# A change to a kernel

A Trainium2 kernel in raw Bass. Each change is traced through the code before it is run; then its result is given, and at the end why.

## The inputs

The reference program's inputs, by name, type and shape:

~~~text
L0_attn_resid: float32 [4, 1024, 256]
L0_attn_norm_w: float32 [256]
L0_attn_skip_w: float32 [512, 256]
L0_attn_in_w: float32 [512, 256]
L0_attn_conv_w: float32 [512, 4]
L0_attn_conv_b: float32 [512]
L0_attn_wd1: float32 [128, 512]
L0_attn_wd2: float32 [512, 128]
L0_attn_wd2_b: float32 [512]
L0_attn_wB: float32 [16, 512]
L0_attn_wC: float32 [16, 512]
L0_attn_A_log: float32 [512, 16]
L0_attn_W_D: float32 [512]
L0_attn_out_w: float32 [256, 512]
L0_ffn_Wr: float32 [256, 8]
L0_ffn_W1: float32 [8, 256, 512]
L0_ffn_V1: float32 [8, 256, 512]
L0_ffn_W2: float32 [8, 512, 256]
~~~

## The kernel

This version passes the check below. Parts that the changes do not touch are left out, as marked.

~~~python
import concourse.bass as bass
from concourse import mybir
from contextlib import ExitStack
F32 = mybir.dt.float32
I32 = mybir.dt.int32
ALU = mybir.AluOpType
ACT = mybir.ActivationFunctionType
AX = mybir.AxisListType
P = 128
BATCH, SEQ, D = 4, 1024, 256
E, N, R, TAPS = 512, 16, 128, 4
EXPERTS, FF, TOPK = 8, 512, 2
EPS = 1e-5
TOKENS = BATCH * SEQ
KD, KE = D // P, E // P
CH = 256
SUB = CH // P
CHUNKS = TOKENS // CH
CPB = SEQ // CH
# ... lines 20 to 35 stand in the diff
O_PIECES = [("O2", 0), ("O2", 1), ("O1",), ("O3", 0), ("O3", 1)]
O_PLACES = {
    1: [0, 0, 3, 6, 10],
    14: [1, 1, 3, 17, 18],
    15: [3, 8, 9, 11, 12],
# ... lines 41 to 60 stand in the diff
    at = [[] for _ in range(2 * N)]
    def put(table, kinds, chunk):
        for place, kind in zip(table.get(c, table["other"]), kinds):
            at[place].append((kind + (chunk,)) if len(kind) > 1 else (kind[0], 0, chunk))
    if c >= 1:
        put(O_PLACES, O_PIECES, c - 1)
    if c + 1 < CHUNKS:
        put(B_PLACES, B_PIECES, c + 1)
    places = F_PLACES[c if c in F_PLACES else {5: "five", 6: "six"}[FFN_TILES[c]]]
    if c == 0:
        work = [("R", i) for i in range(TT // 2 + 2)]
    elif c == 1:
        work = [("M", r) for r in range(ROUNDS)] + [("MF",), ("FB", -1)]
    elif c <= LAST_FFN:
        first = sum(FFN_TILES[k] for k in FFN_TILES if k < c)
        work = [(kind, first + k) for k in range(FFN_TILES[c]) for kind in ("FA", "FB", "FC")]
    else:
        work = [("FA", JT), ("FC", JT), ("CP", 0), ("LL",), ("CP", 1)]
    assert len(work) == len(places)
    for place, piece in zip(places, work):
        at[place].append(piece)
# ... lines 82 to 96 stand in the diff
    return c % CPB < CPB - 1
def carry_copies(w):
    return sum(carried(2 * k // (2 * N)) for k in range(w // 2 + 1)) if w >= 0 else 0
LATER = {
    "PE": {"M": 3, "B5": 3},
# ... lines 102 to 108 stand in the diff
    at = [[] for _ in every]
    for g, place in enumerate(every):
        for piece in place:
            at[min(g + LATER[engine].get(piece[0], 0), len(at) - 1)].append(piece)
    return at
def epilogue():
    last = CHUNKS - 1
    return [("O1", 0, last), ("O3", 0, last), ("O3", 1, last)]
def banks_of(piece):
    kind = piece[0]
    if kind == "B2" or kind == "O2":
        return ["G"] if piece[1] == 0 else ["V"]
    if kind == "O3" or kind == "B4":
        return ["H"] if piece[1] == 0 else ["V"]
    if kind == "FA":
        return (["H"] if piece[1] < JT else []) + (["G"] if piece[1] > 0 else [])
    if kind == "FB":
        return (["V"] if piece[1] >= 0 else []) + (["X"] if piece[1] + 1 < JT else [])
    if kind == "FC":
# ... lines 128 to 134 stand in the diff
def count_uses():
    order = list(prologue())
    for c in range(CHUNKS):
        for place in pieces(c):
            order += place
    order += epilogue()
    uses, count = {}, {"H": 0, "V": 0, "X": 0, "G": 0}
    for piece in order:
# ... lines 143 to 146 left out
    for place in places_of("POOL"):
        for piece in place:
# ... lines 149 to 151 left out
def mamba_moe(nc, x, norm_w, skip_wT, in_wT, conv_w, conv_b, wd1T, wd2T, wd2_b, wBCT, A_log, W_D, out_wT,
# ... lines 153 to 155 left out
    with ctx:
        def sb(name, shape, dt=F32):
            return ctx.enter_context(nc.sbuf_tensor(name, shape, dt))
        def sem(name):
            return ctx.enter_context(nc.semaphore(name))
# ... lines 161 to 170 left out
        wd1 = sb("wd1", [P, KE, R])
        wd2 = sb("wd2", [P, E])
        wbc = sb("wbc", [P, KE, 2 * N])
        outw = sb("outw", [P, KE, D])
        wrt = sb("wrt", [P, KD, EXPERTS])
        cw = sb("cw", [P, KE, TAPS])
        cb = sb("cb", [P, KE])
        db = sb("db", [P, KE])
        Am = sb("Am", [P, KE, N])
        WD = sb("WD", [P, KE])
        nw = sb("nw", [P, KD])
        idn = sb("idn", [P, P])
# ... lines 183 to 194 stand in the diff
        meta = sb("meta", [P, JT])
        idx = sb("idx", [P, JT], I32)
        whole = sb("whole", [P, TOPK * TT], I32)
        te = sb("te", [1, JT], I32)
        xch = sb("xch", [P, 2, SUB, D])
        rnT = sb("rnT", [P, 2, KD, CH])
        xin = sb("xin", [P, KE, TAPS - 1 + CH])
        dg = sb("dg", [P, KE, P])
        tap = sb("tap", [P, TAPS - 1, CH])
        tqO = sb("tqO", [P, 2, 2, CH])
        x2 = sb("x2", [P, 2, KE, CH])
        delta = sb("delta", [P, 2, KE, CH])
        yT = sb("yT", [P, SUB, E])
        y1 = sb("y1", [P, KE, CH])
        dtT = sb("dtT", [P, CH])
# ... lines 210 to 219 left out
        tok, th, vs, gT, xT = (scr[:, i:j] for i, j in zip(cuts, cuts[1:]))
        tok = tok.rearrange("p (i d) -> p i d", d=D)
        xT = xT.rearrange("p (i k t) -> p i k t", i=2, k=KD)
        resid = [th.rearrange("p (i d) -> p i d", d=D), vs.rearrange("p (i d) -> p i d", d=D)]
        last = th.rearrange("p (i d) -> p i d", d=D)
        empty = gT[:, 0:D]
        brow = tap[0:2 * N, 0, :]
        xall = w1[:, :].rearrange("p (t d) -> p t d", t=TT)
# ... lines 228 to 240 left out
        yps = ctx.enter_context(nc.psum_tensor("yps", [P, SUB, 2 * P], F32))
        bank = {b: ctx.enter_context(nc.psum_tensor(f"bank{b}", [P, 512], F32)) for b in "HVXG"}
# ... lines 243 to 257 left out
        stat = sem("stat")
        sact = sem("sact")
        full = {b: sem("full_" + b) for b in "HVXG"}
        free = {b: sem("free_" + b) for b in "HVXG"}
        z_done = sem("z_done")
# ... lines 263 to 282 left out
        brow_w = sem("brow_w")
# ... lines 284 to 291 left out
        xn_r = sem("xn_r")
# ... lines 293 to 299 left out
        def at_least(eng, s, value):
            if value > 0:
                eng.wait_ge(s, value)
        def wait_full(eng, b, piece):
            at_least(eng, full[b], USES[b, piece] + 1)
        def wait_free(eng, b, piece):
            at_least(eng, free[b], USES[b, piece])
        def wait_taken(eng, b, piece):
            at_least(eng, free[b], USES[b, piece] + 1)
        def wait_added(eng, piece):
            at_least(eng, added, 16 * ADDS[piece])
        def wait_landed(eng, piece):
            at_least(eng, added, 16 * (ADDS[piece] + 1))
        def wait_residual(eng):
            for i in range(2):
                eng.wait_ge(res_out[i], 16 * TT // 4)
        def wait_rows(eng):
            eng.wait_ge(xt_zero, 16)
# ... lines 318 to 324 stand in the diff
        def add_delta(eng, ops, c):
            eng.wait_ge(spx, 6 * c + 6)
            wait_taken(eng, "V", ("B4", 1, c))
            ops.tensor_tensor(delta[:, c % 2, :, :], delta[:, c % 2, :, :], y1[:, :, :], ALU.add).then_inc(dlt, 1)
        FIRST_LOADS, SMALL_LOADS, LATE_LOADS = 5, 7, 5
        @block.sync
        def _(sp):
            def load_quarter(t):
                sp.dma_start(xall[:, t:t + 8, :], x_rows[t * P:(t + 8) * P, :].rearrange("(t p) d -> p t d", p=P)).then_inc(ld_x[t // 8], 16)
            def load_chunk(c):
                if c >= 2:
                    wait_full(sp, "G", ("B1", 0, c - 2))
                sp.dma_start(xch[:, c % 2, :, :], x_rows[c * CH:(c + 1) * CH, :].rearrange("(s p) d -> p s d", p=P)).then_inc(ld_xch[c % 2], 16)
            def load_rows(k):
                c, q, n = unit(2 * k)
                if k >= ROW_PAIRS:
                    sp.wait_ge(s_part, 2 * (k - ROW_PAIRS) + 2)
                if q == 0 and n == 0:
                    sp.wait_ge(brow_w, 32 * (c + 1))
                sp.dma_start(bcr[:, k % ROW_PAIRS * 2:k % ROW_PAIRS * 2 + 2, :],
                             brow_d[N * c + n:N * c + n + 2, :].unsqueeze(0).to_broadcast([P, 2, 2 * CH])).then_inc(ld_bc[k % ROW_PAIRS], 16)
            def do(piece):
# ... lines 347 to 353 stand in the diff
                        sp.dma_start(brow_d[N * c:N * (c + 1), k * CH:(k + 1) * CH], tap[N * k:N * (k + 1), 0, :]).then_inc(brow_w, 16)
                    if c == 0:
                        load_rows(0)
                        load_rows(1)
                elif kind == "O3":
                    s, c = piece[1], piece[2]
# ... lines 360 to 363 left out
                elif kind == "R" and piece[1] < TT // 2:
# ... lines 365 to 368 left out
                    sp.wait_ge(xn_r, 2 * (i + 1))
                    sp.dma_start(xt[2 * i * P:2 * (i + 1) * P, :].rearrange("(s p) d -> p s d", p=P),
                                 tok[:, 2 * i % 4:2 * i % 4 + 2, :]).then_inc(xt_out[i % 2], 16)
                    sp.wait_ge(res_set, 2 * (i + 1))
                    sp.dma_start(acc[2 * i * P:2 * (i + 1) * P, :].rearrange("(s p) d -> p s d", p=P),
                                 resid[i % 2]).then_inc(res_out[i % 2], 16)
                elif kind == "R" and piece[1] == TT // 2:
                    sp.dma_start(v1[:, :].rearrange("p (e k f) -> p e k f", e=EXPERTS, k=KD), V1.rearrange("e (k p) f -> p e k f", p=P)).then_inc(ld_v1, 16)
                    sp.wait_ge(xn_r, TT)
# ... lines 378 to 382 left out
                elif kind == "CP":
                    t0, t1 = ((0, TT - 2 * SUB), (TT - 2 * SUB, TT - SUB))[piece[1]]
# ... lines 385 to 400 left out
            ):
                for dst, src in loads:
                    sp.dma_start(dst, src).then_inc(done, 16)
            for t in range(0, TT, 8):
                load_quarter(t)
            for dst, src in [(wrt[:, :, :], Wr.rearrange("(k p) e -> p k e", p=P)),
# ... lines 407 to 409 left out
                sp.dma_start(dst, src).then_inc(ld_late, 16)
            for piece in prologue():
                do(piece)
            at = places_of("SP")
            for w in range(UNITS):
                if w % 2 == 0 and w // 2 + 2 < UNITS // 2:
                    load_rows(w // 2 + 2)
                for piece in at[w]:
                    do(piece)
            for piece in epilogue():
                do(piece)
            sp.wait_ge(o_out, 16 * 4)
        @block.scalar
        def _(act):
            act.dma_start(idn[:, :], ident).then_inc(ld_first, 16)
# ... lines 425 to 434 stand in the diff
                c, q, n = unit(w)
                if q == 0 and n == 0:
                    act.wait_ge(dlt, c + 1)
                at_least(act, s_scan, 2 * (w - EXP_SLOTS) + 2)
                for i in range(2):
                    e = 2 * q + i
                    nc.scalar.activation(aexp[:, w % EXP_SLOTS, i, :], delta[:, c % 2, e, :], ACT.Exp,
                                         scale=Am[:, e, n:n + 1]).then_inc(s_a, 1)
            def fill_ups(w):
# ... lines 444 to 446 left out
                at_least(act, s_b, w)
                nc.scalar.activation(ups[:, :, :], x2[:, c % 2, 2 * q:2 * q + 2, :], ACT.Copy).then_inc(xps, 1)
            def take_sum(w):
                c, q, n = unit(w)
                act.wait_ge(s_sum, w + 1)
                if c >= 1:
                    wait_full(act, "V", ("O1", 0, c - 1))
# ... lines 454 to 466 stand in the diff
                    for k in range(KD):
                        ins = nc.scalar.activation(rnT[:, c % 2, k, :], bank["G"][:, k * CH:(k + 1) * CH], ACT.Identity,
                                                   scale=nw[:, k:k + 1])
                    ins.then_inc(free["G"], 1)
                elif kind == "B2":
                    q, c = piece[1], piece[2]
                    b = "G" if q == 0 else "V"
                    at_least(act, conv, KE * c)
                    if q == 0:
# ... lines 476 to 481 left out
                        nc.scalar.activation(xin[:, :, 0:TAPS - 1], src, ACT.Copy).then_inc(halo, 1)
                    act.wait_ge(halo, c + 1)
                    wait_full(act, b, piece)
                    nc.scalar.activation(xin[:, 2 * q:2 * q + 2, TAPS - 1:], bank[b][:, :].rearrange("p (k t) -> p k t", k=2),
                                         ACT.Copy).then_inc(free[b], 1)
                elif kind == "CV" and piece[2] not in DVE_CONV:
                    e, c = piece[1], piece[2]
                    act.wait_ge(conv, KE * c + e)
                    wait_taken(act, "G" if e < 2 else "V", ("B2", e // 2, c))
                    if e == 0 and c >= 2:
                        wait_x2_read(act, c)
                    at_least(act, brow_w, 32 * c)
                    nc.scalar.activation(x2[:, c % 2, e, :], xin[:, e, 0:CH], ACT.Identity, bias=cb[:, e:e + 1], scale=cw[:, e, 0:1])
                    for w in range(1, TAPS):
                        ins = nc.scalar.activation(tap[:, w - 1, :], xin[:, e, w:w + CH], ACT.Copy, scale=cw[:, e, w:w + 1])
                    ins.then_inc(cva, 1)
                elif kind == "X2":
                    c = piece[2]
                    act.wait_ge(conv, KE * (c + 1))
                    nc.scalar.activation(x2[:, c % 2, :, :], x2[:, c % 2, :, :], ACT.Silu).then_inc(x2r, 1)
# ... lines 502 to 513 stand in the diff
                    if c >= 1:
                        at_least(act, dlt, c)
                    if c >= 2:
                        wait_full(act, "V", ("O3", 1, c - 2))
                        act.wait_ge(uu, 2 * (c - 1))
                    wait_full(act, b, piece)
                    for i in range(2):
                        e = 2 * q + i
                        nc.scalar.activation(y1[:, e, :], bank[b][:, i * CH:(i + 1) * CH], ACT.Abs,
                                             bias=db[:, e:e + 1]).then_inc(spx, 1)
                        ins = nc.scalar.activation(delta[:, c % 2, e, :], bank[b][:, i * CH:(i + 1) * CH], ACT.Relu,
                                                   bias=db[:, e:e + 1])
                    ins.then_inc(free[b], 1)
                elif kind == "SP":
                    step, c = piece[1], piece[2]
                    if step == 0:
                        act.wait_ge(spx, 6 * c + 4)
                        nc.scalar.activation(y1[:, :, :], y1[:, :, :], ACT.Exp, scale=-1.0).then_inc(spx, 1)
                    else:
                        act.wait_ge(spx, 6 * c + 5)
                        nc.scalar.activation(y1[:, :, :], y1[:, :, :], ACT.Ln, bias=1.0).then_inc(spx, 1)
                elif kind == "O2":
# ... lines 536 to 538 left out
                    if c >= 1:
                        wait_taken(act, "HV"[q], ("O1", 0, c - 1))
                    nc.scalar.activation(tqO[:, q, :, :], bank[b][:, :].rearrange("p (k t) -> p k t", k=2),
                                         ACT.Silu).then_inc(free[b], 1)
                elif kind == "O3":
# ... lines 544 to 546 left out
                    if c < CHUNKS - 1:
                        wait_full(act, b, piece)
                        if c > 0:
                            wait_landed(act, ("O3", 1, c - 1))
                        nc.scalar.activation(mst[:, s, :], bank[b][:, 0:D], ACT.Copy).then_inc(free[b], 1)
                elif kind == "R":
                    i = piece[1]
                    if i < TT // 2:
                        if i >= 2:
# ... lines 556 to 563 stand in the diff
                            at_least(act, lgt, t - 1)
                            nc.scalar.activation(xT[:, k, :, :], bank["HV"[k]][:, 0:D].rearrange("p (k t) -> p k t", k=KD),
                                                 ACT.Copy).then_inc(free["HV"[k]], 1)
                elif kind == "RA":
                    act.wait_ge(stat, STAT_LOGITS)
                    nc.scalar.activation(rt[:, 1], rt[:, 0], ACT.Exp).then_inc(sact, 1)
                elif kind == "FA":
                    j = piece[1]
                    if j < JT:
                        wait_full(act, "H", piece)
                        if j > 0:
                            wait_taken(act, "V", ("FB", j - 1))
                        nc.scalar.activation(th, bank["H"][:, :], ACT.Tanh, scale=0.5).then_inc(s_th, 1)
                    if j > 0:
                        wait_full(act, "G", piece)
                        if j > 1:
                            wait_full(act, "X", ("FC", j - 1))
                        nc.scalar.activation(gT, bank["G"][:, :], ACT.Copy).then_inc(free["G"], 1)
                elif kind == "FB":
                    j = piece[1]
                    if j + 1 < JT:
                        wait_full(act, "X", piece)
                        nc.scalar.activation(xT[:, (j + 1) % 2, :, :], bank["X"][:, 0:D].rearrange("p (k t) -> p k t", k=KD),
                                             ACT.Copy).then_inc(free["X"], 1)
                elif kind == "FC" and piece[1] > 0:
# ... lines 589 to 592 left out
                        wait_rows(act)
                    if j >= 2:
                        wait_landed(act, ("FC", j - 1))
                    nc.scalar.activation(tok[:, 2 + j % 2, :], bank["X"][:, 0:D], ACT.Identity,
                                         scale=meta[:, j:j + 1]).then_inc(free["X"], 1)
            for piece in prologue():
# ... lines 599 to 607 stand in the diff
                exps(w)
            at = places_of("ACT")
            for w in range(UNITS):
                if w + EXP_AHEAD < UNITS:
                    exps(w + EXP_AHEAD)
                if (w + 2) % N == 0 and w + 2 < UNITS:
                    fill_ups(w + 2)
                if w >= SUM_LAG and (w - SUM_LAG) % N == N - 1:
                    take_sum(w - SUM_LAG)
                for piece in at[w]:
# ... lines 618 to 622 left out
        def _(pool):
# ... lines 624 to 631 left out
            for e in range(KE):
                nc.gpsimd.tensor_scalar(dg[:, e, :], idn[:, :], WD[:, e:e + 1], None, ALU.mult).then_inc(dg_set, 1)
            pool.wait_ge(aprep, 1)
            nc.gpsimd.tensor_scalar(Am[:, :, :], Am[:, :, :], -1.0, 1.0, ALU.mult, ALU.mult).then_inc(wprep, 1)
            def parts(w):
                pool.wait_ge(s_scan, 2 * w + 2)
                at_least(pool, s_sum, w - PART_SLOTS + 1)
                nc.gpsimd.tensor_tensor(part[:, w % PART_SLOTS, :, :], hb[:, w % STATE_SLOTS, :, :],
                                        bcr[:, w % (2 * ROW_PAIRS), CH:2 * CH].unsqueeze(1).to_broadcast([P, 2, CH]),
                                        ALU.mult).then_inc(s_part, 1)
            def gather(j):
                if j >= 2:
                    wait_full(pool, "X", ("FB", j - 3))
                nc.gpsimd.indirect_dma_start(out=tok[:, j % 2, :], out_offset=None, in_=xt,
                                             in_offset=bass.IndirectOffsetOnAxis(ap=idx[:, j:j + 1], axis=0)).then_inc(ld_xs[j % 2], 16)
            def do(piece):
                kind = piece[0]
                if kind == "R" and piece[1] < TT // 2:
                    i = piece[1]
                    if i == 0:
                        pool.wait_ge(stat, STAT_LN[1])
                        for k in range(TT // 8):
                            pool.wait_ge(ld_x[k], 16)
# ... lines 655 to 661 stand in the diff
                    k = KE * (c - len([k for k in DVE_CONV if k < c])) + e
                    pool.wait_ge(cva, k + 1)
                    nc.gpsimd.tensor_tensor(x2[:, c % 2, e, :], x2[:, c % 2, e, :], tap[:, 0, :], ALU.add).then_inc(cvs, 1)
                    nc.gpsimd.tensor_tensor(tap[:, 1, :], tap[:, 1, :], tap[:, 2, :], ALU.add).then_inc(cvs, 1)
                    pool.wait_ge(cvs, 2 * k + 2)
                    nc.gpsimd.tensor_tensor(x2[:, c % 2, e, :], x2[:, c % 2, e, :], tap[:, 1, :], ALU.add).then_inc(conv, 1)
                elif kind == "DL" and piece[2] not in DVE_DELTA:
                    add_delta(pool, nc.gpsimd, piece[2])
                elif kind == "M":
                    r = piece[1]
                    at = slice(r * ROUND, (r + 1) * ROUND)
                    which, whose = vals[r % 2][:, :, JT:2 * JT], vals[r % 2][:, :, 0:JT]
                    pool.wait_ge(val_set, 3 * r + 1)
                    nc.gpsimd.tensor_tensor(whose, which, back[:, at].unsqueeze(2).to_broadcast([P, ROUND, JT]), ALU.mult).then_inc(val_set, 1)
                    pool.wait_ge(val_set, 3 * r + 2)
                    nc.gpsimd.tensor_tensor(which, which, score[:, at].unsqueeze(2).to_broadcast([P, ROUND, JT]), ALU.mult).then_inc(val_set, 1)
# ... lines 678 to 704 left out
            at = places_of("POOL")
# ... lines 706 to 715 left out
        def _(pe):
            pe.wait_ge(ld_first, 16 * FIRST_LOADS)
            def sum_parts(w):
# ... lines 719 to 722 left out
                for s in range(SUB):
                    for i in range(2):
                        mm = pe.matmul(yps[:, s, i * P:(i + 1) * P], part[:, w % PART_SLOTS, i, s * P:(s + 1) * P], idn[:, :],
                                       start=(n == 0 and s == 0 and i == 0), stop=(n == N - 1 and s == SUB - 1 and i == 1),
                                       is_transpose=True, skip_group_check=True)
                mm.then_inc(s_sum, 1)
            def do(piece):
                kind = piece[0]
                if kind == "B1":
                    c = piece[2]
                    wait_free(pe, "G", piece)
                    for s in range(SUB):
                        pe.wait_ge(z_done, SUB * c + s + 1)
                        for k in range(KD):
                            mm = pe.transpose(bank["G"][:, k * CH + s * P:k * CH + (s + 1) * P],
                                              xch[:, c % 2, s, k * P:(k + 1) * P], idn[:, :])
                    mm.then_inc(full["G"], 1)
                elif kind == "B2" or kind == "O2":
# ... lines 741 to 744 left out
                    wait_taken(pe, "G", ("B1", 0, c))
                    for i in range(2):
                        e = 2 * q + i
                        for k in range(KD):
                            mm = pe.matmul(bank[b][:, i * CH:(i + 1) * CH], w[:, k, e * P:(e + 1) * P],
                                           rnT[:, c % 2, k, :], start=(k == 0), stop=(k == KD - 1))
                    mm.then_inc(full[b], 1)
                elif kind == "B3":
                    c = piece[2]
                    wait_free(pe, "G", piece)
                    pe.wait_ge(x2r, c + 1)
# ... lines 756 to 764 stand in the diff
                    q, c = piece[1], piece[2]
                    b = "HV"[q]
                    wait_taken(pe, "G", ("B3", 0, c))
                    wait_free(pe, b, piece)
                    for i in range(2):
                        e = 2 * q + i
                        mm = pe.matmul(bank[b][:, i * CH:(i + 1) * CH], wd2[:, e * P:(e + 1) * P], dtT[:, :],
                                       start=True, stop=True)
                    mm.then_inc(full[b], 1)
                elif kind == "O1":
                    c = piece[2]
                    pe.wait_ge(dg_set, KE)
                    pe.wait_ge(y_taken, 2 * (c + 1))
                    for q, b in enumerate("HV"):
# ... lines 779 to 782 left out
                        for s in range(SUB):
                            for i in range(2):
                                e = 2 * q + i
                                mm = pe.matmul(bank[b][:, i * CH + s * P:i * CH + (s + 1) * P], yT[:, s, e * P:(e + 1) * P], idn[:, :],
                                               start=False, stop=(s == SUB - 1 and i == 1), is_transpose=True, skip_group_check=True)
                        mm.then_inc(full[b], 1)
                elif kind == "O3":
# ... lines 790 to 792 left out
                    wait_taken(pe, "H", ("O1", 0, c))
# ... lines 794 to 796 left out
                    for k in range(KE):
                        mm = pe.matmul(bank[b][:, 0:D], y1[:, k, s * P:(s + 1) * P], outw[:, k, :],
                                       start=(k == 0), stop=(k == KE - 1))
                    mm.then_inc(full[b], 1)
                elif kind == "R":
# ... lines 802 to 804 left out
                    if i >= 2:
                        for k, t in enumerate((2 * i - 4, 2 * i - 3)):
                            wait_taken(pe, "HV"[k], ("R", i - 1))
                            for kd in range(KD):
                                mm = pe.matmul(bank["X"][:, t * EXPERTS:(t + 1) * EXPERTS], xT[:, k, kd, :], wrt[:, kd, :],
                                               start=(kd == 0), stop=(kd == KD - 1))
                            mm.then_inc(lgt, 1)
                    if 1 <= i <= TT // 2:
                        for k, t in enumerate((2 * i - 2, 2 * i - 1)):
                            wait_free(pe, "HV"[k], piece)
                            pe.wait_ge(xn_r, t + 1)
                            for kd in range(KD):
                                mm = pe.transpose(bank["HV"[k]][:, kd * P:(kd + 1) * P], tok[:, t % 4, kd * P:(kd + 1) * P], idn[:, :])
# ... lines 818 to 824 left out
                elif kind == "M":
# ... lines 826 to 828 left out
                    for k in range(ROUND):
                        mm = pe.matmul(bank["X"][:, 0:2 * JT], hot[r % 2][:, k, :], vals[r % 2][:, k, :],
                                       start=(r == 0 and k == 0), stop=(r == ROUNDS - 1 and k == ROUND - 1))
                    mm.then_inc(placed if r < ROUNDS - 1 else full["X"], 1)
                elif kind == "FA":
                    j = piece[1]
                    if j < JT:
# ... lines 836 to 841 left out
                        for k in range(KD):
                            mm = pe.matmul(bank["H"][:, :], xT[:, j % 2, k, :], w1[:, bass.ds(col + k * FF, FF)],
                                           start=(k == 0), stop=(k == KD - 1))
                        mm.then_inc(full["H"], 1)
                    if j > 0:
                        wait_free(pe, "G", piece)
                        wait_taken(pe, "V", ("FB", j - 1))
                        for k in range(FF // P):
                            mm = pe.transpose(bank["G"][:, k * P:(k + 1) * P], vs[:, k * P:(k + 1) * P], idn[:, :])
                        mm.then_inc(full["G"], 1)
                elif kind == "FB":
                    j = piece[1]
                    if j + 1 < JT:
# ... lines 855 to 858 left out
                        for k in range(KD):
                            mm = pe.transpose(bank["X"][:, k * P:(k + 1) * P], tok[:, (j + 1) % 2, k * P:(k + 1) * P], idn[:, :])
                        mm.then_inc(full["X"], 1)
                    if j >= 0:
# ... lines 863 to 865 left out
                        for k in range(KD):
                            mm = pe.matmul(bank["V"][:, :], xT[:, j % 2, k, :], v1[:, bass.ds(columns[j] + k * FF, FF)],
                                           start=(k == 0), stop=(k == KD - 1))
                        mm.then_inc(full["V"], 1)
                elif kind == "FC" and piece[1] > 0:
                    j = piece[1] - 1
                    wait_taken(pe, "G", ("FA", j + 1))
# ... lines 873 to 875 left out
                    for k in range(FF // P):
                        mm = pe.matmul(bank["X"][:, 0:D], gT[:, k * P:(k + 1) * P], w2[:, bass.ds(columns[j] + k * D, D)],
                                       start=(k == 0), stop=(k == FF // P - 1))
                    mm.then_inc(full["X"], 1)
# ... lines 880 to 882 left out
            at = places_of("PE")
            for w in range(UNITS):
                if w >= SUM_LAG:
                    sum_parts(w - SUM_LAG)
                for piece in at[w]:
# ... lines 888 to 892 left out
        @block.vector
        def _(dve):
            done = [0]
            def link(ins):
                done[0] += 1
                ins.then_inc(stat, 1)
# ... lines 899 to 905 stand in the diff
                        dve.wait_ge(ld_xch[0], 16)
                    elif t == t0 or t % 8 == 0:
                        dve.wait_ge(ld_x[t // 8], 16)
                    at_least(dve, bst, 2 * t - 2)
# ... lines 910 to 939 stand in the diff
                    dve.wait_ge(dlt, c + 1)
                dve.wait_ge(xps, w // N + 1)
                v.tensor_tensor(ups[:, :, :], ups[:, :, :], delta[:, c % 2, 2 * q:2 * q + 2, :], ALU.mult).then_inc(uu, 1)
            def products(w):
                dve.wait_ge(uu, w // N + 1)
                dve.wait_ge(ld_bc[w // 2 % ROW_PAIRS], 16 * (w // 2 // ROW_PAIRS + 1))
                at_least(dve, s_scan, 2 * (w - 2) + 2)
                v.tensor_tensor(bps[w % 2][:, :, :], ups[:, :, :],
                                bcr[:, w % (2 * ROW_PAIRS), 0:CH].unsqueeze(1).to_broadcast([P, 2, CH]), ALU.mult).then_inc(s_b, 1)
# ... lines 949 to 954 left out
            def scan(w, i):
                c, q, n = unit(w)
                if i == 0:
# ... lines 958 to 960 left out
                    if c % CPB > 0:
                        dve.wait_ge(s_cc, carry_copies(w - 2 * N))
                dve.wait_ge(s_a, 2 * w + i + 1)
                first = 0.0 if c % CPB == 0 else carry[:, q, n, i:i + 1]
                v.tensor_tensor_scan(hb[:, w % STATE_SLOTS, i, :], aexp[:, w % EXP_SLOTS, i, :], bps[w % 2][:, i, :],
                                     first, ALU.mult, ALU.add).then_inc(s_scan, 1)
# ... lines 967 to 970 left out
            def wide(a):
                return a.unsqueeze(2).to_broadcast([P, TT, EXPERTS])
            def router_logits():
                dve.wait_ge(lgt, TT)
                link(v.tensor_copy(lg, bank["X"][:, 0:TT * EXPERTS].rearrange("p (t e) -> p t e", t=TT)))
                link(v.tensor_reduce(m1, lg, AX.X, ALU.max))
# ... lines 977 to 983 stand in the diff
            def router_pick(src, m, oh):
                eid = csts[:, 0:TT * EXPERTS].rearrange("p (t e) -> p t e", t=TT)
                link(v.tensor_reduce(m, src, AX.X, ALU.min))
                link(v.tensor_tensor(eq, src, wide(m), ALU.is_equal))
                link(v.scalar_tensor_tensor(out=cand.rearrange("p t e -> p (t e)"), in0=eq.rearrange("p t e -> p (t e)"), scalar=-100.0,
                                            in1=eid.rearrange("p t e -> p (t e)"), op0=ALU.mult, op1=ALU.add))
                link(v.tensor_reduce(id1, cand, AX.X, ALU.min))
                link(v.tensor_tensor(oh, cand, wide(id1), ALU.is_equal))
            def router_others():
                link(v.scalar_tensor_tensor(out=gt2.rearrange("p t e -> p (t e)"), in0=oh1.rearrange("p t e -> p (t e)"), scalar=2.0,
                                            in1=gt.rearrange("p t e -> p (t e)"), op0=ALU.mult, op1=ALU.add))
# ... lines 995 to 1002 left out
            def router_counts():
                steps128 = csts[:, TT * EXPERTS:TT * EXPERTS + TT]
                wait_full(dve, "H", ("RP",))
                wait_full(dve, "V", ("RP",))
                v.tensor_copy(tot, bank["V"][:, 0:TT * EXPERTS].rearrange("p (t e) -> p t e", t=TT)).then_inc(free["V"], 1)
                wait_taken(dve, "V", ("RP",))
# ... lines 1009 to 1019 left out
                v.tensor_tensor(slot, inc, bank["H"][:, 0:TT * EXPERTS].rearrange("p (t e) -> p t e", t=TT), ALU.add).then_inc(free["H"], 1)
# ... lines 1021 to 1047 left out
            def value_rows(r):
                if r >= 2:
                    dve.wait_ge(placed, r - 1)
                at = slice(r * ROUND, (r + 1) * ROUND)
                tiles = csts[:, TT * EXPERTS + TT:TT * EXPERTS + TT + JT].unsqueeze(1).to_broadcast([P, ROUND, JT])
                at_least(dve, val_set, 3 * r)
                v.tensor_tensor(vals[r % 2][:, :, JT:2 * JT], tiles, tile[:, at].unsqueeze(2).to_broadcast([P, ROUND, JT]), ALU.is_equal).then_inc(val_set, 1)
                if r == 0:
                    dve.wait_ge(ones_set, 2)
                v.tensor_tensor(hot[r % 2], steps.unsqueeze(1).to_broadcast([P, ROUND, P]),
                                lane[:, at].unsqueeze(2).to_broadcast([P, ROUND, P]), ALU.is_equal).then_inc(hot_set, 1)
            def do(piece):
                kind = piece[0]
                if kind in ("CV", "CW") and piece[2] in DVE_CONV:
                    e, c = piece[1], piece[2]
                    first = 3 * (KE * len([k for k in DVE_CONV if k < c]) + e)
                    if kind == "CV":
                        wait_taken(dve, "G" if e < 2 else "V", ("B2", e // 2, c))
                        if e == 0 and c >= 2:
                            wait_x2_read(dve, c)
                        v.tensor_scalar(x2[:, c % 2, e, :], xin[:, e, 0:CH], cw[:, e, 0:1], cb[:, e:e + 1],
                                        ALU.mult, ALU.add).then_inc(cvd, 1)
                    for w in ((1,) if kind == "CV" else (2, 3)):
                        dve.wait_ge(cvd, first + w)
                        v.scalar_tensor_tensor(out=x2[:, c % 2, e, :], in0=xin[:, e, w:w + CH], scalar=cw[:, e, w:w + 1],
                                               in1=x2[:, c % 2, e, :], op0=ALU.mult, op1=ALU.add).then_inc(cvd if w < TAPS - 1 else conv, 1)
                elif kind == "O1":
                    c = piece[2]
                    if c >= 1:
                        wait_full(dve, "V", ("O3", 1, c - 1))
                    dve.wait_ge(dlt, min(c + 2, CHUNKS))
                    for q, b in enumerate("HV"):
                        wait_taken(dve, "GV"[q], ("O2", q, c))
                        wait_full(dve, b, piece)
                        v.tensor_tensor(y1[:, 2 * q:2 * q + 2, :], bank[b][:, :].rearrange("p (k t) -> p k t", k=2), tqO[:, q, :, :],
# ... lines 1083 to 1090 stand in the diff
                elif kind == "RC":
                    router_gates()
                    router_pick(gt, m1, oh1)
                    router_others()
                elif kind == "RD":
                    router_pick(gt2, m2, oh2)
                    router_scores()
                elif kind == "RB":
                    router_counts()
                elif kind == "RE":
                    router_slots()
                    v.tensor_tensor_scan(steps, ones, ones, -1.0, ALU.mult, ALU.add).then_inc(ones_set, 1)
                elif kind == "M":
                    value_rows(piece[1])
                elif kind == "MF":
                    wait_full(dve, "X", piece)
                    v.tensor_copy(meta[:, :], bank["X"][:, JT:2 * JT]).then_inc(idx_set, 1)
                    where = rt[:, 0].rearrange("p t e -> p (t e)")[:, 0:JT]
                    v.tensor_scalar(where, bank["X"][:, 0:JT], idb[:, TT:TT + 1], 0.25, ALU.add, ALU.add).then_inc(free["X"], 1)
                    wait_taken(dve, "X", piece)
                    v.tensor_copy(idx[:, :], where).then_inc(idx_set, 1)
                elif kind == "FA" and piece[1] < JT:
                    j = piece[1]
                    dve.wait_ge(s_th, j + 1)
                    v.scalar_tensor_tensor(out=th, in0=th, scalar=1.0, in1=bank["H"][:, :],
                                           op0=ALU.add, op1=ALU.mult).then_inc(free["H"], 1)
# ... lines 1117 to 1122 left out
                    v.tensor_tensor(vs, th, bank["V"][:, :], ALU.mult).then_inc(free["V"], 1)
# ... lines 1124 to 1134 left out
            at = places_of("DVE")
# ... lines 1136 to 1174 left out
~~~

## The check

Each version is built for the chip and then run in the instruction-level simulator with its race detector on. The run must end, and the outputs must be finite and agree with the reference within bounds. A version can fail by a data race, a semaphore race, a deadlock, NaN or inf, wrong values, a read of memory that it has not written, or a refusal by the build. The simulator fills memory that was never written with NaN and refuses most reads of bytes that still belong to an earlier tile.

## Change 1, to the kernel above

~~~diff
--- before.py
+++ after.py
@@ -20,16 +20,16 @@
 TT = TOKENS // P
 JT = TOKENS * TOPK // P + EXPERTS
 GROUPS = ((0, SUB), (SUB, TT))
-STAT_VAR, STAT_RMS, STAT_LN = (1, 19), (9, 27), (18, 36)
-STAT_LOGITS, STAT_MASK, STAT_END = 39, 58, 82
+STAT_VAR, STAT_LN = (2, 11), (9, 18)
+STAT_LOGITS, STAT_MASK, STAT_END = 21, 40, 64
 WE = KD * FF
 assert WE == (FF // P) * D
-B_PIECES = [("B1",), ("B2", 0), ("CV", 0), ("CW", 0), ("B2", 1), ("CV", 1), ("CW", 1), ("CV", 2), ("CW", 2), ("CV", 3), ("CW", 3), ("X2",), ("B3",), ("B4", 0), ("B4", 1), ("SP", 0), ("SP", 1), ("DL",)]
+B_PIECES = [("B1",), ("B2", 0), ("CV", 0), ("CW", 0), ("B2", 1), ("CV", 1), ("CW", 1), ("CV", 2), ("CW", 2), ("CV", 3), ("CW", 3), ("X2",), ("B3",), ("B4", 0), ("B4", 1), ("B5",), ("SP", 0), ("SP", 1), ("DL",)]
 B_PLACES = {
-    0: [0, 2, 5, 6, 6, 8, 8, 10, 11, 13, 13, 15, 18, 21, 22, 22, 28, 28],
-    1: [3, 4, 6, 6, 6, 9, 9, 10, 12, 13, 14, 14, 21, 22, 27, 27, 27, 27],
-    14: [4, 4, 6, 6, 6, 9, 11, 16, 16, 18, 19, 20, 23, 24, 24, 25, 26, 27],
-    "other": [3, 6, 7, 7, 12, 12, 12, 14, 14, 17, 17, 18, 22, 24, 24, 24, 27, 27],
+    0: [2, 2, 5, 6, 6, 8, 8, 10, 11, 13, 13, 15, 18, 21, 22, 22, 22, 28, 28],
+    1: [3, 4, 6, 6, 6, 9, 9, 10, 12, 13, 14, 14, 21, 22, 27, 27, 27, 27, 27],
+    14: [4, 4, 6, 6, 6, 9, 11, 16, 16, 18, 19, 20, 23, 24, 24, 24, 25, 26, 27],
+    "other": [3, 6, 7, 7, 12, 12, 12, 14, 14, 17, 17, 18, 22, 24, 24, 24, 24, 27, 27],
 }
 FFN_TILES = {c: {2: 4, 3: 5, 4: 5, 5: 5, 14: 5}.get(c, 6) for c in range(2, 15)}
 ROUNDS, ROUND = 8, TOPK * TT // 8
@@ -41,20 +41,24 @@
     "other": [1, 1, 3, 14, 19],
 }
 F_PLACES = {
-    0: [0, 3, 4, 9, 10, 12, 13, 17, 20, 23, 25, 25, 25, 27, 27, 27, 27, 29],
+    0: [2, 3, 4, 9, 10, 12, 13, 17, 20, 23, 25, 25, 25, 27, 27, 27, 27, 29],
     1: [2, 4, 6, 9, 12, 14, 21, 23, 27, 28],
     2: [0, 2, 5, 5, 8, 14, 17, 27, 28, 29, 30, 31],
     "five": [0, 4, 7, 8, 9, 11, 14, 16, 18, 20, 21, 26, 28, 29, 31],
     "six": [0, 0, 4, 7, 8, 9, 11, 14, 14, 17, 17, 20, 26, 27, 28, 29, 29, 30],
     15: [0, 22, 29, 29, 29],
 }
-RA_PLACES = [29, 29, 29, 30, 30, 30]
+RA_FIRST = 24
+RA_PLACES = {
+    "router": [5, 5, 5, 6, 6, 6],
+}
+ST_PLACE = 1
 LAST_GATE = (25, 27)
 DVE_CONV = (0, 2)
 EXP_SLOTS, STATE_SLOTS, PART_SLOTS, ROW_PAIRS = 4, 4, 2, 4
 UNITS = CHUNKS * 2 * N
 EXP_AHEAD, PART_LAG, SUM_LAG = 2, 1, 2
-DVE_DELTA = (2,)
+DVE_DELTA = (0, 2)
 FIRST_FFN, LAST_FFN = min(FFN_TILES), max(FFN_TILES)
 assert sum(FFN_TILES.values()) == JT
 def pieces(c):
@@ -82,15 +86,17 @@
     if c == CHUNKS - 1:
         for q, place in enumerate(LAST_GATE):
             at[place].append(("O2", q, c))
+    for place, kind in zip(RA_PLACES["router"], ("RA", "RC", "RD", "RP", "RB", "RE")):
+        if (RA_FIRST + place) // (2 * N) == c:
+            at[(RA_FIRST + place) % (2 * N)].append((kind,))
     if c == 0:
-        for place, kind in zip(RA_PLACES, ("RA", "RC", "RD", "RP", "RB", "RE")):
-            at[place].append((kind,))
+        at[ST_PLACE].insert(0, ("ST",))
     return at
 def prologue():
     b2 = [("B2", q, 0) for q in range(KE // 2)]
     convs = [(k, e, 0) for e in range(KE) for k in ("CV", "CW")]
     x2 = [("X2", 0, 0)]
-    return [("B1", 0, 0)] + b2 + convs + x2 + [("B3", 0, 0), ("B4", 0, 0), ("B4", 1, 0), ("SP", 0, 0), ("SP", 1, 0), ("DL", 0, 0), ("ST",)]
+    return [("B1", 0, 0)] + b2 + convs + x2 + [("B3", 0, 0), ("B4", 0, 0), ("B4", 1, 0), ("B5", 0, 0), ("SP", 0, 0), ("SP", 1, 0), ("BN",), ("DL", 0, 0)]
 def unit(w):
     return w // (2 * N), w // N % 2, w % N
 def carried(c):
@@ -102,7 +108,7 @@
     "ACT": {"B4": 1, "SP": 1, "O2": 1, "B3": 2, "X2": 1, "B5": 1, "D": 1, "B2": 1},
     "DVE": {"FA": 1, "FB": 1, "X2": 2, "O1": 1, "O2": 3, "DL": 3},
     "POOL": {"FC": 2, "O3": 6, "CW": 1, "CV": 2, "MF": 1, "D": 5, "O2": 1, "DL": 2, "FA": 2, "RES": 6, "O1": 1, "R": 1},
-    "SP": {"B3": 4, "R": 1, "B1": 3, "D": 4, "MF": 5, "FC": 4, "FA": 5},
+    "SP": {"B5": 4, "R": 1, "B1": 3, "D": 4, "MF": 5, "FC": 4, "FA": 5},
 }
 def places_of(engine):
     every = [place for c in range(CHUNKS) for place in pieces(c)]
@@ -128,7 +134,7 @@
         return ["X"] if piece[1] > 0 else []
     if kind == "R":
         return ["H", "V"] if 1 <= piece[1] <= TT // 2 else []
-    return {"B1": ["G"], "B3": ["G"], "O1": ["H", "V"],
+    return {"B1": ["G"], "B3": ["G"], "B5": ["G"], "O1": ["H", "V"],
             "RP": ["H", "V"], "MF": ["X"]}.get(kind, [])
 def adds(piece):
     return (piece[0] == "FC" and piece[1] > 0) or (piece[0] == "O3" and piece[1] == 1 and piece[2] < CHUNKS - 1)
@@ -183,12 +189,11 @@
         edge = sb("edge", [P, KE, TAPS - 1])
         st6 = sb("st6", [P, 2, 6])
         mv = sb("mv", [P, TT, 2])
-        sq = sb("sq", [P, TT])
-        ta = sb("ta", [P, TT])
-        rstd = sb("rstd", [P, TT])
-        nmr = sb("nmr", [P, TT])
-        s2 = sb("s2", [P, TT])
-        nm2 = sb("nm2", [P, TT])
+        sq = sb("sq", [P, 2, TT])
+        ta = sb("ta", [P, 2, TT])
+        rs2 = sb("rs2", [P, 2, TT])
+        nm2 = sb("nm2", [P, 2, TT])
+        warm = sb("warm", [P, 1])
         r1 = sb("r1", [P, TT])
         ids = sb("ids", [P, TT + 1], I32)
         idb = sb("idb", [P, TT + 1])
@@ -318,7 +323,7 @@
             for i in range(2):
                 eng.wait_ge(xt_out[i], 16 * TT // 4)
         def wait_x2_read(eng, c):
-            wait_full(eng, "G", ("B3", 0, c - 2))
+            wait_full(eng, "G", ("B5", 0, c - 2))
             eng.wait_ge(xps, 2 * (c - 1))
             wait_full(eng, "H", ("O1", 0, c - 2))
             wait_full(eng, "V", ("O1", 0, c - 2))
@@ -347,7 +352,7 @@
                 kind = piece[0]
                 if kind == "B1" and piece[2] + 1 < CHUNKS:
                     load_chunk(piece[2] + 1)
-                elif kind == "B3":
+                elif kind == "B5":
                     c = piece[2]
                     wait_taken(sp, "G", piece)
                     for k in range(2):
@@ -425,10 +430,8 @@
             act.dma_start(nw[:, :], norm_w).then_inc(ld_first, 16)
             def roots(g):
                 t0, t1 = GROUPS[g]
-                for step in (STAT_VAR, STAT_RMS):
-                    act.wait_ge(stat, step[g])
-                    nc.scalar.activation(sq[:, t0:t1], ta[:, t0:t1], ACT.Sqrt).then_inc(sact, 1)
-                act.wait_ge(stat, STAT_LN[g])
+                act.wait_ge(stat, STAT_VAR[g])
+                nc.scalar.activation(sq[:, :, t0:t1], ta[:, :, t0:t1], ACT.Sqrt).then_inc(sact, 1)
             roots(0)
             act.wait_ge(ld_first, 16 * FIRST_LOADS)
             def exps(w):
@@ -454,13 +457,17 @@
                 nc.scalar.activation(yT[:, :, 2 * q * P:2 * (q + 1) * P], yps[:, :, :], ACT.Copy).then_inc(y_taken, 1)
             def do(piece):
                 kind = piece[0]
-                if kind == "B1":
+                if kind == "ST":
+                    roots(1)
+                elif kind == "B1":
                     c = piece[2]
                     act.wait_ge(ld_xch[c % 2], 16 * (c // 2 + 1))
+                    if c < 2:
+                        act.wait_ge(stat, STAT_LN[c])
                     for s in range(SUB):
                         t = SUB * c + s
                         nc.scalar.activation(xch[:, c % 2, s, :], xch[:, c % 2, s, :], ACT.Identity,
-                                             bias=nm2[:, t:t + 1], scale=s2[:, t:t + 1]).then_inc(z_done, 1)
+                                             bias=nm2[:, 1, t:t + 1], scale=rs2[:, 1, t:t + 1]).then_inc(z_done, 1)
                     wait_full(act, "G", piece)
                     if c >= 2:
                         wait_full(act, "V", ("O2", 1, c - 2))
@@ -502,12 +509,15 @@
                 elif kind == "B3":
                     c = piece[2]
                     wait_full(act, "G", piece)
-                    at_least(act, brow_w, 32 * c)
                     if c >= 1:
                         wait_full(act, "V", ("B4", 1, c - 1))
-                    nc.scalar.activation(dtT[:, :], bank["G"][:, 0:CH], ACT.Copy)
+                    nc.scalar.activation(dtT[:, :], bank["G"][:, 0:CH], ACT.Copy).then_inc(free["G"], 1)
+                elif kind == "B5":
+                    c = piece[2]
+                    wait_full(act, "G", piece)
+                    at_least(act, brow_w, 32 * c)
                     act.wait_ge(conv, KE * (c + 1))
-                    nc.scalar.activation(brow, bank["G"][0:2 * N, CH:2 * CH], ACT.Copy).then_inc(free["G"], 1)
+                    nc.scalar.activation(brow, bank["G"][0:2 * N, 0:CH], ACT.Copy).then_inc(free["G"], 1)
                 elif kind == "B4":
                     q, c = piece[1], piece[2]
                     b = "HV"[q]
@@ -556,8 +566,8 @@
                             wait_full(act, "V", ("R", i - 1))
                             act.wait_ge(xt_out[i % 2], 16 * (i // 2))
                         for t in (2 * i, 2 * i + 1):
-                            nc.scalar.activation(tok[:, t % 4, :], xall[:, t, :], ACT.Identity, bias=nmr[:, t:t + 1],
-                                                 scale=rstd[:, t:t + 1]).then_inc(xn_r, 1)
+                            nc.scalar.activation(tok[:, t % 4, :], xall[:, t, :], ACT.Identity, bias=nm2[:, 0, t:t + 1],
+                                                 scale=rs2[:, 0, t:t + 1]).then_inc(xn_r, 1)
                     if 1 <= i <= TT // 2:
                         for k, t in enumerate((2 * i - 2, 2 * i - 1)):
                             wait_full(act, "HV"[k], piece)
@@ -599,9 +609,9 @@
                 if piece == ("X2", 0, 0):
                     act.wait_ge(ld_small, 16 * SMALL_LOADS)
                     nc.scalar.activation(Am[:, :, :], Am[:, :, :], ACT.Exp).then_inc(aprep, 1)
-                if piece == ("ST",):
-                    roots(1)
                 do(piece)
+                if piece == ("X2", 0, 0):
+                    nc.scalar.activation(warm[:, :], db[:, 0:1], ACT.Exp)
             act.wait_ge(wprep, 1)
             fill_ups(0)
             for w in range(EXP_AHEAD):
@@ -655,7 +665,7 @@
                     at_least(pool, res_out[i % 2], 16 * (i // 2))
                     for k in range(2):
                         t = 2 * i + k
-                        nc.gpsimd.tensor_scalar(resid[i % 2][:, k, :], xall[:, t, :], r1[:, t:t + 1], nmr[:, t:t + 1],
+                        nc.gpsimd.tensor_scalar(resid[i % 2][:, k, :], xall[:, t, :], r1[:, t:t + 1], nm2[:, 0, t:t + 1],
                                                 ALU.mult, ALU.add).then_inc(res_set, 1)
                 if kind == "CW" and piece[2] not in DVE_CONV:
                     e, c = piece[1], piece[2]
@@ -756,9 +766,13 @@
                     if c == 0:
                         pe.wait_ge(ld_small, 16 * SMALL_LOADS)
                     for k in range(KE):
-                        pe.matmul(bank["G"][:, 0:CH], wd1[:, k, :], x2[:, c % 2, k, :], start=(k == 0), stop=(k == KE - 1))
+                        mm = pe.matmul(bank["G"][:, 0:CH], wd1[:, k, :], x2[:, c % 2, k, :], start=(k == 0), stop=(k == KE - 1))
+                    mm.then_inc(full["G"], 1)
+                elif kind == "B5":
+                    c = piece[2]
+                    wait_free(pe, "G", piece)
                     for k in range(KE):
-                        mm = pe.matmul(bank["G"][0:2 * N, CH:2 * CH], wbc[:, k, :], x2[:, c % 2, k, :],
+                        mm = pe.matmul(bank["G"][0:2 * N, 0:CH], wbc[:, k, :], x2[:, c % 2, k, :],
                                        start=(k == 0), stop=(k == KE - 1))
                     mm.then_inc(full["G"], 1)
                 elif kind == "B4":
@@ -899,7 +913,7 @@
                 dve.wait_ge(stat, done[0])
             v = nc.vector
             v.memset(ones, 1.0).then_inc(ones_set, 1)
-            def statistics(g):
+            def moments(g):
                 t0, t1 = GROUPS[g]
                 for t in range(t0, t1):
                     if g == 0:
@@ -910,30 +924,26 @@
                     v.bn_stats(st6[:, t % 2, :], xch[:, 0, t, :] if g == 0 else xall[:, t, :]).then_inc(bst, 1)
                     dve.wait_ge(bst, 2 * t + 1)
                     v.bn_aggr(mv[:, t, :], st6[:, t % 2, :]).then_inc(bst, 1)
+            def inverse_roots(g):
+                t0, t1 = GROUPS[g]
                 dve.wait_ge(bst, 2 * t1)
                 mean, var = mv[:, t0:t1, 0], mv[:, t0:t1, 1]
-                root, under, rs, s, r = (a[:, t0:t1] for a in (sq, ta, rstd, s2, r1))
-                def inverse_root(dst):
-                    link(v.reciprocal(dst, root))
-                    link(v.tensor_tensor(root, dst, dst, ALU.mult))
-                    link(v.tensor_tensor(root, root, under, ALU.mult))
-                    link(v.tensor_scalar(root, root, -0.5, 1.5, ALU.mult, ALU.add))
-                    link(v.tensor_tensor(dst, dst, root, ALU.mult))
-                link(v.tensor_scalar(under, var, EPS, None, ALU.add))
-                dve.wait_ge(sact, 2 * g + 1)
-                inverse_root(rs)
-                link(v.tensor_tensor(r, rs, rs, ALU.mult))
-                link(v.tensor_tensor(r, r, var, ALU.mult))
-                link(v.tensor_scalar(under, r, EPS, None, ALU.add))
-                assert done[0] == STAT_RMS[g]
-                dve.wait_ge(sact, 2 * g + 2)
-                inverse_root(s)
-                link(v.tensor_tensor(s, s, rs, ALU.mult))
-                link(v.scalar_tensor_tensor(out=nmr[:, t0:t1], in0=mean, scalar=-1.0, in1=rs, op0=ALU.mult, op1=ALU.mult))
-                link(v.scalar_tensor_tensor(out=nm2[:, t0:t1], in0=mean, scalar=-1.0, in1=s, op0=ALU.mult, op1=ALU.mult))
-                link(v.tensor_scalar(r, rs, 1.0, None, ALU.add))
+                root, under, rs = (a[:, :, t0:t1] for a in (sq, ta, rs2))
+                link(v.tensor_scalar(under[:, 0, :], var, EPS, None, ALU.add))
+                link(v.tensor_scalar(under[:, 1, :], var, 1.0 + EPS, EPS * EPS, ALU.mult, ALU.add))
+                assert done[0] == STAT_VAR[g]
+                dve.wait_ge(sact, g + 1)
+                link(v.reciprocal(rs, root))
+                link(v.tensor_tensor(root, rs, rs, ALU.mult))
+                link(v.tensor_tensor(root, root, under, ALU.mult))
+                link(v.tensor_scalar(root, root, -0.5, 1.5, ALU.mult, ALU.add))
+                link(v.tensor_tensor(rs, rs, root, ALU.mult))
+                link(v.scalar_tensor_tensor(out=nm2[:, :, t0:t1], in0=mean.unsqueeze(1).to_broadcast([P, 2, t1 - t0]), scalar=-1.0, in1=rs,
+                                            op0=ALU.mult, op1=ALU.mult))
+                link(v.tensor_scalar(r1[:, t0:t1], rs[:, 0, :], 1.0, None, ALU.add))
                 assert done[0] == STAT_LN[g]
-            statistics(0)
+            moments(0)
+            inverse_roots(0)
             def scale_by_delta(w):
                 c, q, n = unit(w)
                 if q == 0:
@@ -977,7 +987,7 @@
                 link(v.tensor_tensor(lg, lg, wide(m1), ALU.subtract))
                 assert done[0] == STAT_LOGITS, done
             def router_gates():
-                dve.wait_ge(sact, 5)
+                dve.wait_ge(sact, 3)
                 link(v.tensor_reduce(den, gt, AX.X, ALU.add))
                 link(v.reciprocal(den, den))
                 link(v.tensor_tensor(gt, gt, wide(den), ALU.mult))
@@ -1083,8 +1093,10 @@
                                         ALU.mult).then_inc(free[b], 1)
                 elif kind == "DL" and piece[2] in DVE_DELTA:
                     add_delta(dve, v, piece[2])
+                elif kind == "BN":
+                    moments(1)
                 elif kind == "ST":
-                    statistics(1)
+                    inverse_roots(1)
                 elif kind == "RA":
                     dve.wait_ge(ld_late, 16 * LATE_LOADS)
                     router_logits()
~~~

### Trace

1. Diff in order.
   - STAT constants change. B5 joins B_PIECES and every B_PLACES row. For chunk 0, B1 moves from place 0 to 2 and R 0 moves to place 2.
   - RA_PLACES becomes a dict, ST_PLACE = 1, and DVE_DELTA gains 0.
   - `pieces` inserts ST. The prologue gains B5 and BN.
   - SP's LATER entry changes from `"B3": 4` to `"B5": 4`. `banks_of` gives B5 bank G.
   - sq, ta, rs2 and nm2 become [P, 2, TT]; `warm` is new; rstd, nmr and s2 go.
   - `wait_x2_read` waits on B5. SP stores brow at B5.
   - ACT: one Sqrt per group, a stat wait in B1, B3 split into B3 and B5, and a warm-up Exp.
   - Pool reads nm2[:, 0]. PE splits B3/B5 over bank G.
   - DVE splits `statistics` into `moments` and `inverse_roots`. `router_gates` waits sact 3.

2. Statistics arithmetic. Formerly s = rs / sqrt(rs²·var + EPS), with rs² = 1/(var + EPS). That equals 1/sqrt(var + EPS·var + EPS²), which is `1.0 + EPS` and `EPS * EPS` in the new line. The Newton step uses the same `under` and `root`. The values agree.

3. Counts on `stat`. Group 0: two links give 2 = STAT_VAR[0]; then reciprocal, three root updates, rs, nm2 and r1 give 9 = STAT_LN[0]. Group 1 gives 11 and 18. Three router links give 21 = STAT_LOGITS. 58 and 82 both drop by 18, to 40 and 64. `sact`: roots(0), roots(1) and RA give 1, 2, 3, so `dve.wait_ge(sact, 3)` matches.

4. Could ACT read nm2/rs2 before DVE writes them, now that `roots` no longer waits STAT_LN? B1 has `act.wait_ge(stat, STAT_LN[c])` for c < 2: 9 covers token tiles 0–1, 18 covers the rest. R 0 sits at place 2 behind B1 of chunk 1 in the same list, and ACT has no LATER entry for B1 or R. Pool waits `STAT_LN[1]` before reading nm2[:, 0] and r1. The reads are ordered.

5. Could ST at w=1 deadlock? ACT runs exps(3), which needs no s_scan value (2·(3−4)+2 = 0), then roots(1) waiting for stat 11. DVE issues the two links without ACT, then waits sact 2, which roots(1) supplies. BN ran in the prologue, so `bst` reaches 2·t1. The exchange completes.

6. Operands. `mean.unsqueeze(1).to_broadcast([P, 2, t1 - t0])` is a strided SBUF read on VectorE, with the scalar an immediate. The Sqrt over [P, 2, n] is an SBUF operand of ScalarE. B5 writes bank G partitions 0–31, columns 0–255, and ACT copies those same bytes. `warm` is written and not read in the printed lines; db's load list is not fully printed, but the Exp follows the `ld_small` wait. No refusal shows.

7. Splitting G. B3 now frees G after dtT, and B5 takes it again through `wait_free(pe, "G", piece)`. B4 waits on B3's release. B5's start=True pass clears only bits of a region ACT has already drained, so data is ordered. `wait_x2_read` on B5 also implies B3, because PE issues B3 first. The moved brow_w wait still precedes the write of tap as brow. Data hazards look closed; placement is next.

8. Where does SP run B5? `at[min(g + LATER[engine].get(piece[0], 0), ...)]` adds 4. B5 is entry 15 of each row:
   - c=0: place 22, SP at 26.
   - c=1: place 27, SP at 31.
   - other: place 24, SP at 28.
   - c=14: place 24, SP at 28.

   Formerly brow was stored at B3: 18+4 = 22, 21+4 = 25, 22+4 = 26 and 23+4 = 27.

9. Who consumes brow_d? SP's own loop, at the head of each even w: `if w % 2 == 0 and w // 2 + 2 < UNITS // 2: load_rows(w // 2 + 2)`, before `for piece in at[w]`. In `load_rows(k)`, `c, q, n = unit(2 * k)`, and at q = n = 0, `sp.wait_ge(brow_w, 32 * (c + 1))`. The two stores of B5 on SP add 16 each, 32 a chunk.
   - w=28: k = 16, unit(32) = chunk 1, wait 64. B5 of chunk 1 ran on SP at w=26. Met.
   - w=60: k = 32, unit(64) = chunk 2, wait 96. B5 of chunk 2 was put at c=1, place 27, so SP has it at 32 + 31 = 63. At w=60, SP has issued stores for chunks 0 and 1 only: brow_w stops at 64.

   Does something else raise brow_w? The printed increment is the one inside SP's B5 branch, and every brow_w wait counts 32 per chunk, so the counting leaves room for no other. SP waits in program order for a store that stands three units later in its own stream. It cannot go on.

10. Would a middle trip survive without that? c=2: SP reaches w=64+28=92, k=48, chunk 3, wait 128. B5 of chunk 3 is in at[92], but `load_rows` comes first in that trip. It is stuck again, so the slack is negative in every row except c=0.

11. PE carries `"B5": 3`, idle until now. Could that also close a cycle? For c=0, PE runs B5 at 25 and ACT at 23. ACT's B4 1 and B5 precede R 9 at 23; PE's R 9 needs H and V freed by B4 and xn_r 18 from R 8, both already supplied, so PE reaches 25. That one opens.

12. A six-tile chunk, c=6: B5 counts at place 24 in `count_uses`, and the fifth FA stands at place 26. PE issues FA at 26 and B5 at 27. FA's G transposes do `wait_free(pe, "G", piece)`, whose use number follows the piece order and so includes B5. ACT frees B5 only after `full["G"]` from PE's later B5. The lines filling USES (143–146) are left out, but `order` is built from `pieces(c)` without LATER, so a second cycle is expected here. Five-tile chunks have FA at 20 and 28, outside the gap.

13. What the SP stop does downstream: rows for chunk 2 never arrive, so `dve.wait_ge(ld_bc[...])` in `products(64)` stays unmet, scans stop, and Pool, PE and ACT follow. Nothing before w=60 was found unordered or unwritten.

14. Weighing. The statistics rewrite is consistent in counts and values. SP's wait for brow_w 96 at w=60, ahead of its own stores at w=63, holds on every schedule and comes before the PE cycle at c=6. The forecast is a deadlock.

Verdict before the run: it deadlocks (chance of passing: 3 in 100).

### Result

The version deadlocked.

~~~text
DeadlockException: Deadlock detected!
simulate(): machine quiescent with 15 timeline(s) still parked — deadlock:
  Core 0: SP waits for an instruction of its own.
  Core 0: SP is stuck at I-217 (DMACopy, kernel.py:349): brow_w (Sem152) is 64 and must be >= 96. SP I-221 (DMACopy, kernel.py:359) would add 16, but comes 2 instructions after this wait, on the same engine; 27 more instructions would add to it.
  Core 0: DVE is stuck at I-17299 (EventSemaphore, just before kernel.py:957): ld_bc0 (Sem153) is 128 and must be >= 144. SP I-217 (DMACopy, kernel.py:349) would add 16, but SP is stuck at it; 55 more instructions would add to it.
  Core 0: PL is stuck at I-5099 (EventSemaphore, just before kernel.py:649): s_scan (Sem159) is 127 and must be >= 128. DVE I-17302 (TensorScalarPtr, kernel.py:975) would add 1, but comes 2 instructions after I-17299, where DVE is stuck; 896 more instr
~~~

## Trying a fix

Step 9 found it: brow_w 64 against 96 is chunk 2's wait at w=60, its stores at w=63. B5 must reach SP by place 27, so row 1 moves to 24 and the SP delay becomes 3. Step 12's PE delay is the same slip and is dropped.

~~~diff
--- before.py
+++ after.py
@@ -28,5 +28,5 @@
 B_PLACES = {
     0: [2, 2, 5, 6, 6, 8, 8, 10, 11, 13, 13, 15, 18, 21, 22, 22, 22, 28, 28],
-    1: [3, 4, 6, 6, 6, 9, 9, 10, 12, 13, 14, 14, 21, 22, 27, 27, 27, 27, 27],
+    1: [3, 4, 6, 6, 6, 9, 9, 10, 12, 13, 14, 14, 21, 22, 27, 24, 27, 27, 27],
     14: [4, 4, 6, 6, 6, 9, 11, 16, 16, 18, 19, 20, 23, 24, 24, 24, 25, 26, 27],
     "other": [3, 6, 7, 7, 12, 12, 12, 14, 14, 17, 17, 18, 22, 24, 24, 24, 24, 27, 27],
@@ -105,9 +105,9 @@
     return sum(carried(2 * k // (2 * N)) for k in range(w // 2 + 1)) if w >= 0 else 0
 LATER = {
-    "PE": {"M": 3, "B5": 3},
+    "PE": {"M": 3},
     "ACT": {"B4": 1, "SP": 1, "O2": 1, "B3": 2, "X2": 1, "B5": 1, "D": 1, "B2": 1},
     "DVE": {"FA": 1, "FB": 1, "X2": 2, "O1": 1, "O2": 3, "DL": 3},
     "POOL": {"FC": 2, "O3": 6, "CW": 1, "CV": 2, "MF": 1, "D": 5, "O2": 1, "DL": 2, "FA": 2, "RES": 6, "O1": 1, "R": 1},
-    "SP": {"B5": 4, "R": 1, "B1": 3, "D": 4, "MF": 5, "FC": 4, "FA": 5},
+    "SP": {"B5": 3, "R": 1, "B1": 3, "D": 4, "MF": 5, "FC": 4, "FA": 5},
 }
 def places_of(engine):
~~~

SP now stores at place 25 for c=0 and 27 elsewhere, always before the row load at 28. PE issues B5 at 22 or 24 and ACT copies at 23 or 25, so FA at 26 keeps its counted order in G. Rows through unit 31 are already issued when SP waits. The new risk is B5 before B4 1 in chunk 1, which use different banks. A fault in left-out lines could still show; a pass is likely. Chance of passing: 85 in 100.

The patched version passed the check.

The pass confirms that the stores at SP places 25 and 27 cure the row wait. The PE hunk was not tried alone, so step 12's cycle stays unproven; the patched version was not run on a chip. "Rows through unit 31" holds for SP's wait at the row load of place 28, but not for its wait at the stores in c=0, where SP at 25 has loaded only through unit 29. The B3/B5 split stays; SP gives up one unit of its delay for B5, and PE gives up all three.

## Why change 1 failed

The code sets the rule: within a unit SP runs `load_rows(w // 2 + 2)` before `for piece in at[w]`, so the stores for the next chunk must stand below place 28. Before the change the delay of 4 hung on B3, which put them at 22 to 27.

A chip would hang too: the Trainium skill's DMA page has the issuing sequencer perform a DMA's semaphore wait before dispatch.

The trace in hindsight. The forecast was right. Steps 8 and 9 decided it, and step 13's `products(64)` matches the reported ld_bc0 wait.

Step 9's inference that nothing else raises brow_w is confirmed: 4 stores done, I-221 and 27 more make 32, two for each of 16 chunks.

Step 10 holds by order rather than by units: in c=2 both stand in w=92, load first. It was not run. Step 12's PE cycle (B5 at 27, FA at 26) rests on the left-out lines that fill USES and was not run either. The patched version drops PE's `"B5": 3`, so B5 at 24 precedes FA at 26 there.

To carry over. When a piece of a static schedule is split and its store moves to the new half with its engine delay, recompute place plus delay in every row. Compare it with the unit in which the same in-order engine first waits for that store, counting order inside the unit.
